# A change to a kernel

A Trainium2 kernel in raw Bass. Each change is traced through the code before it is run; then its result is given, and at the end why.

## The inputs

From the reference program:

~~~python
kernel_name = 'mk_xattn_ffn_d2_seqx_r4_6a32d1'
~~~

The reference program's inputs, by name, type and shape:

~~~text
x: float32 [2, 1024, 256]
ctx_1024: float32 [2, 154, 256]
fside_BxSxS2_0: float32 [2, 1024, 154]
mask_BxSxS2_ik0: int32 [2, 1024, 154]
L0_xattn_wq: float32 [256, 256]
L0_xattn_bq: float32 [256]
L0_xattn_wk: float32 [256, 256]
L0_xattn_bk: float32 [256]
L0_xattn_wv: float32 [256, 256]
L0_xattn_bv: float32 [256]
L0_xattn_wo: float32 [256, 256]
L0_xattn_bo: float32 [256]
L0_ffn_gate_w: float32 [8, 256]
L0_ffn_wg: float32 [8, 1024, 256]
L0_ffn_wu: float32 [8, 1024, 256]
L0_ffn_wd: float32 [8, 256, 1024]
L1_xattn_Wq: float32 [256, 256]
L1_xattn_bq: float32 [256]
L1_xattn_Wk: float32 [256, 256]
L1_xattn_bk: float32 [256]
L1_xattn_Wv: float32 [256, 256]
L1_xattn_bv: float32 [256]
L1_xattn_beta_risk: float32 []
L1_xattn_beta_prio: float32 []
L1_xattn_beta_impl: float32 []
L1_ffn_Wg: float32 [8, 256]
L1_ffn_W1: float32 [8, 256, 1024]
L1_ffn_W2: float32 [8, 512, 256]
~~~

## The kernel

This version passes the check below. Parts that the changes do not touch are left out, as marked.

~~~python
from contextlib import ExitStack
import concourse.bass as bass
from concourse import mybir
ALU = mybir.AluOpType
ACT = mybir.ActivationFunctionType
AX = mybir.AxisListType.X
F32, F16, BF16 = mybir.dt.float32, mybir.dt.float16, mybir.dt.bfloat16
I32, U32 = mybir.dt.int32, mybir.dt.uint32
P = 128
D = 256
KC = D // P
H = 16
DK = D // H
B = 2
E = 8
TOP = 2
N = 2048
NT = N // P
GT = 4
NG = NT // GT
GW = GT * P
SK = 154
KM = P
KR = SK - KM
QW = 32
VW = 2 * DK + 1
PENALTY = -1e30
BLK = 256
REGION = N + BLK
MAXBLK = N * TOP // BLK + E
AHEAD = MAXBLK + 2
TB_ROW, TB_PAD = 16, 48
TB_PACKED = 64
PACK = 32
CH = 1024
STAGES = 3
FAR = 1 << 20
EPS = 1e-5
class Chain:
    def __init__(self, eng, sem):
        self.eng, self.sem, self.n = eng, sem, 0
    def __call__(self, ins):
        self.n += 1
        ins.then_inc(self.sem, 1)
    def settle(self):
        self.eng.wait_ge(self.sem, self.n)
def two_layers(nc, a, out):
    with ExitStack() as ctx:
        def sb(name, shape, dt=F32):
            return ctx.enter_context(nc.sbuf_tensor(name, shape, dt))
        sems = {}
        def S(name):
            if name not in sems:
                sems[name] = ctx.enter_context(nc.semaphore(name))
            return sems[name]
        ps = ctx.enter_context(nc.psum_tensor("ps", [P, 8, 512], F32))
        psh = ps[:, :, :].bitcast(F16)
        psb = ps[:, :, :].bitcast(BF16)
        rows = nc.dram_tensor("rows", (E * REGION, 2 * D), F16, kind="Internal").ap()
        q_out = nc.dram_tensor("q_out", (NG, 2, D, GW), F16, kind="Internal").ap()
        k_out = nc.dram_tensor("k_out", (B, 2, D, SK), F16, kind="Internal").ap()
        meta = [nc.dram_tensor(f"meta{n}", (E * REGION, 2), F32, kind="Internal").ap() for n in range(2)]
        attended = nc.dram_tensor("attended", (N, D), F32, kind="Internal").ap()
        WS = 6144
# ... lines 65 to 71 left out
        def part(arena, at, shape, dt=F32, rows=P):
            size = 1
            for n in shape[1:]:
                size *= n
            width = size * (1 if dt in (F16, BF16) else 2)
            v = arena[0:rows, at:at + width]
            if dt != F16:
                v = v.bitcast(dt)
            if len(shape) > 2:
                names = "abcdef"[:len(shape) - 1]
                v = v.rearrange("p (" + " ".join(names) + ") -> p " + " ".join(names), **dict(zip(names[1:], shape[2:])))
            return v, at + width
# ... lines 84 to 125 left out
        betas = sb("betas", [P, 4])
        phi, keys_at = part(keys, 0, [P, NT, SK])
# ... lines 128 to 131 left out
        pen, _ = part(penalties, 0, [P, NT, SK], BF16)
# ... lines 133 to 156 left out
        e_ring, _ = part(expo, 0, [P, 4, GW])
        p_hi, at = part(probs, 0, [P, 20, GW], F16)
        p_lo, _ = part(probs, at, [P, 20, GW], F16)
# ... lines 160 to 170 left out
        q1T, _ = part(queries, 0, [P, KC, GW])
        passed, at = part(queries, 0, [1, AHEAD, E], rows=1)
        skipped, at = part(queries, at, [1, E], rows=1)
        row_of, at = part(queries, at, [1, AHEAD], rows=1)
        in_use, at = part(queries, at, [1, AHEAD], rows=1)
        first_block, at = part(queries, at, [1, E], rows=1)
        room, at = part(queries, at, [1, E], rows=1)
# ... lines 178 to 188 left out
        cumb = sb("cumb", [P, NG + 1, E], BF16)
        ohp = sb("ohp", [P, NT, TOP, E])
        posk = sb("posk", [P, GT, TOP])
        drop = sb("drop", [P, GT, TOP])
        slotf = sb("slotf", [P, NT, TOP])
        idxf = sb("idxf", [P, NT, TOP])
        oh = sb("oh", [P, NT, TOP, E])
        sent = sb("sent", [P, NT, TOP, 2])
        weight, token = sent[:, :, :, 0], sent[:, :, :, 1].bitcast(I32)
        nowhere = sb("nowhere", [P, 16, 2])
        carried = sb("carried", [P, 2, 2])
        slot_s = sb("slot_s", [P, NT, TOP], I32)
        cnt = sb("cnt", [P, E])
        over = sb("over", [P, E, 7])
        nblk = sb("nblk", [P, E])
        lem = sb("lem", [P, E, E])
        blk_end = sb("blk_end", [P, E])
        table = [sb("table0", [1, 96], I32), sb("table1", [1, 96], I32)]
        stage, _ = part(inbox, 0, [P, STAGES, CH])
        slot1, at = part(probs, 0, [P, 2, WS], F16)
        w_hl = [slot0, slot1]
        h_hi, at = part(probs, at, [P, 8, BLK], F16)
        h_lo, at = part(probs, at, [P, 8, BLK], F16)
        s_act, at = part(probs, at, [P, 2, 2 * BLK])
        x_raw, at = part(probs, at, [P, 2, 2 * D], F16)
        h32, keys_at = part(keys, keys_at, [P, 2, 2 * BLK])
        xbT, keys_at = part(keys, keys_at, [P, 2, KC, BLK], F16)
        yb, keys_at = part(keys, keys_at, [P, 2, D])
        class Layer:
            pass
        L = [Layer(), Layer()]
        for n, l in enumerate(L):
# ... lines 221 to 224 left out
            l.hc = l.I // P
            l.pairs = l.hc // 2
            l.meta, l.sums = meta[n], (attended, out)[n]
            l.cap = (N, N * TOP * 5 // 4 // E)[n]
            l.act = (ACT.Silu, ACT.Gelu)[n]
            l.gate_col = lambda kc, c, n=n: (kc * 1024 + c * P)
# ... lines 231 to 233 left out
        def q_bank(g):
            return 6 if g == 1 else 2
        def out_bank(g):
            return 2 if g == NG - 1 else 6
        L[0].chunks = [(a[w], 1024 * i, 2048 * n + 1024 * i) for n, w in enumerate(("wg", "wu", "wd")) for i in range(2)]
        L[1].chunks = [(a["W1"], 0, 0), (a["W1"], 1024, 1024), (a["W2"], 0, 2048)]
        def wait_counted(eng, sem, value):
            eng.wait_ge(sem, value)
            eng.sem_inc(S("counted"), 1)
        block = ctx.enter_context(nc.Block())
        @block.sync
        def _(sp):
# ... lines 246 to 252 left out
            def load_masks(g):
                b, q0 = g // 2, (g % 2) * GW
                sp.dma_start(mask_raw[:, :, :], a["mask"][g * GW:(g + 1) * GW, :].rearrange("(t p) s -> p t s", p=P)).then_inc(S("ld_mask"), 16)
                sp.dma_start(maskT_raw[:, :], a["maskT"][b, 0:KM, q0:q0 + GW]).then_inc(S("ld_mask"), 16)
                sp.dma_start(maskR_raw[0:KR, :], a["maskT"][b, KM:SK, q0:q0 + GW]).then_inc(S("ld_mask"), 16)
# ... lines 258 to 294 left out
            for g in (2, 3):
                sp.dma_start(x[:, g * GT:(g + 1) * GT, :],
                             a["x"][g * GW:(g + 1) * GW, :].rearrange("(t p) d -> p t d", p=P)).then_inc(S(f"ld_x{g}"), 16)
            for n in ("Wk", "Wv"):
                sp.dma_start(w_sb[n][:, :, :], a[n].rearrange("(k p) n -> p k n", p=P)).then_inc(S("ld_kv1"), 16)
# ... lines 300 to 313 left out
            for n in range(3):
                sp.dma_start(betas[:, n:n + 1], a["betas"][n].unsqueeze(0).broadcast_to([P, 1])).then_inc(S("ld_phi"), 16)
            sp.wait_ge(S("nowhere_set"), 1)
            sp.wait_ge(S("zeros_set"), 1)
            for l in L:
                sp.dma_start(l.meta.rearrange("(p b s) d -> p b (s d)", p=P, s=16),
                             nowhere[:, :, :].rearrange("p s d -> p (s d)").unsqueeze(1).broadcast_to([P, E * REGION // (P * 16), 32])).then_inc(S("meta_blank"), 16)
            def keep_rows(l, g, signal):
                sp.dma_start(l.sums[g * GW:(g + 1) * GW, :].rearrange("(t p) d -> p t d", p=P), x[:, g * GT:(g + 1) * GT, :]).then_inc(S(signal), 16)
            def added(l):
                total = sp.value_load(table[l.n][0:1, 8:9], min_val=1, max_val=MAXBLK)
                wait_counted(sp, S(l.r + "_added"), total + 1)
            def fetch(l, e, n):
                src, col, _ = l.chunks[n]
                k = len(l.chunks)
                if isinstance(e, int):
                    if e * k + n >= STAGES:
                        sp.wait_ge(S(f"w_ready{l.n}"), e * k + n - STAGES + 1)
                    w = src[e]
                else:
                    sp.wait_ge(S(f"w_ready{l.n}"), e * k + n - STAGES + 1)
                    w = src[bass.ds(e, 1), :, :].rearrange("e p n -> (e p) n")
                sp.dma_start(stage[:, n % STAGES, :], w[:, col:col + CH]).then_inc(S(f"staged{l.n}_{n}"), 16)
            def clear_padding(l):
                def clear(e, signal):
                    row = sp.value_load(table[l.n][0:1, bass.ds(e + TB_PAD, 1)], min_val=0, max_val=E * REGION - BLK)
                    sp.dma_start(rows[bass.ds(row, BLK), :].rearrange("(p s) d -> p (s d)", p=P),
                                 zeros[:, :].bitcast(F16)).then_inc(S(signal), 16)
                sp.wait_ge(S(l.r + "_table"), 1)
                clear(0, l.r + "_padded_first")
                with sp.Fori(1, E) as e:
                    clear(e, l.r + "_padded")
# ... lines 346 to 348 left out
            k0 = len(L[0].chunks)
            for n in range(STAGES):
                fetch(L[0], 0, n)
            for g in range(NG - 1):
                sp.wait_ge(S("a0_x"), 2 * (g + 1))
                keep_rows(L[0], g, "r0_kept")
            for n in range(STAGES, k0 + STAGES):
                fetch(L[0], n // k0, n % k0)
            sp.wait_ge(S("a0_st"), 20 * NG)
            sp.dma_start(phi[:, :, :], a["phi"].rearrange("(t p) s -> p t s", p=P)).then_inc(S("ld_phi"), 16)
            sp.wait_ge(S("a0_x"), 2 * NG)
            keep_rows(L[0], NG - 1, "r0_kept")
            clear_padding(L[0])
            for n in range(STAGES, k0):
                fetch(L[0], 1, n)
            with sp.Fori(2, E) as e:
                for n in range(k0):
                    fetch(L[0], e, n)
            sp.wait_ge(S("w_ready0"), E * k0)
            for e in range(2):
                for n in range(len(L[1].chunks)):
                    fetch(L[1], e, n)
                if e == 0:
                    added(L[0])
                    for g in range(NG):
                        sp.dma_start(x[:, g * GT:(g + 1) * GT, :],
                                     attended[g * GW:(g + 1) * GW, :].rearrange("(t p) d -> p t d", p=P)).then_inc(S(f"r0_x{g}"), 16)
            for g in range(NG):
                sp.wait_ge(S("a1_x"), GT * (g + 1))
                keep_rows(L[1], g, "r1_kept")
            clear_padding(L[1])
            with sp.Fori(2, E) as e:
                for n in range(len(L[1].chunks)):
                    fetch(L[1], e, n)
            sp.wait_ge(S("r1_kept"), 16 * NG)
            added(L[1])
        @block.gpsimd
        def _(pool):
# ... lines 387 to 397 left out
            ch(pool.memset(onesb[:, :], 1.0))
            ch(pool.iota(iota_i[:, :], pattern=[[1, AHEAD]], base=0, channel_multiplier=0))
            ch.settle()
            ch(pool.tensor_copy(iota[:, :], iota_i[:, :]))
            ch.settle()
            ch(pool.tensor_scalar(thr[:, :], iota8[:, 1:8], float(BLK), None, ALU.mult))
            ch(pool.memset(cumb[:, 0, :], 0.0))
            pool.memset(ctxR[:, :, :, :, :], 0.0).then_inc(S("v_blanks"), 1)
            ch(pool.memset(mean[:, :], 1.0 / D))
            ch(pool.memset(nowhere[:, :, 0], 0.0))
            pool.memset(nowhere[:, :, 1].bitcast(I32), FAR).then_inc(S("nowhere_set"), 1)
            pool.iota(token, pattern=[[P, NT], [0, TOP]], base=0, channel_multiplier=1).then_inc(S("tokens"), 1)
            ch.settle()
            pool.memset(edge[:, :, :].rearrange("p g t -> p (g t)").bitcast(F32), 0.0).then_inc(S("consts"), 1)
# ... lines 412 to 416 left out
            def spread_bias():
                pool.wait_ge(S("ld_bo"), 16)
                rest = bo_f
                for n in range(3):
                    ch(pool.tensor_copy(bo_p[n][:, :], rest[:, :]))
                    ch.settle()
                    if n < 2:
                        ch(pool.tensor_tensor(bo_r[:, :], rest[:, :], bo_p[n][:, :], ALU.subtract))
                        ch.settle()
                        rest = bo_r
                for n in range(3):
                    ch(pool.tensor_scalar(bo_p[n][:, :], bo_p[n][:, :], ident[:, n:n + 1], None, ALU.mult))
                ch.settle()
                ch(pool.tensor_tensor(bo_r[:, :], bo_p[0][:, :], bo_p[1][:, :], ALU.add))
# ... lines 431 to 443 left out
            def low_parts(l, e, slot, chunks):
                k = len(l.chunks)
                for n in chunks:
                    at = l.chunks[n][2]
                    pool.wait_ge(S(f"w_hi{l.n}"), e * k + n + 1)
                    pool.tensor_tensor(w_hl[slot][:, 1, at:at + CH], stage[:, n % STAGES, :], w_hl[slot][:, 0, at:at + CH],
                                       ALU.subtract).then_inc(S(f"w_ready{l.n}"), 1)
            def add_results(l, e):
                tb, r = table[l.n], l.r
                first = pool.value_load(tb[0:1, bass.ds(e, 1)], min_val=0, max_val=MAXBLK - 1)
                end = pool.value_load(tb[0:1, bass.ds(e + 1, 1)], min_val=1, max_val=MAXBLK)
                with pool.Fori(first, end) as g:
                    wait_counted(pool, S(r + "_y"), g + 2)
                    for hf in range(2):
                        pool.indirect_dma_start(
                            out=l.sums, out_offset=bass.IndirectOffsetOnAxis(ap=carried[:, hf, 1:2].bitcast(I32), axis=0),
                            in_=yb[:, hf, :], in_offset=None, bounds_check=N - 1, oob_is_err=False,
                            compute_op=ALU.add).then_inc(S(r + "_stored"), 16)
                    pool.wait_ge(S(r + "_stored"), g * 32 + 32)
                    pool.sem_inc(S(r + "_added"), 1)
            def rest_of_experts(l):
                pool.wait_ge(S(l.r + "_kept"), 16 * NG)
                pool.wait_ge(S(l.r + "_table"), 1)
                low_parts(l, 1, 1, range(len(l.chunks)))
                add_results(l, 0)
                with pool.Fori(0, E // 2 - 1) as pr:
                    for slot in range(2):
                        low_parts(l, pr * 2 + slot + 2, slot, range(len(l.chunks)))
                        add_results(l, pr * 2 + slot + 1)
                add_results(l, E - 1)
            def scatter(l, g):
                r = l.r
                pool.wait_ge(S(r + "_xp"), g + 1)
                pool.wait_ge(S(r + "_slot"), g + 1)
                for t in range(GT):
                    for k in range(TOP):
                        pool.indirect_dma_start(
                            out=rows, out_offset=bass.IndirectOffsetOnAxis(ap=slot_s[:, g * GT + t, k:k + 1], axis=0),
                            in_=xps[g % 2 if l.n else 0][:, t, :], in_offset=None, bounds_check=E * REGION - 1,
                            oob_is_err=False).then_inc(S(f"{r}_scattered{g % 2}"), 16)
            def scatter_weights(l, g):
                r = l.r
                if g == 0:
                    pool.wait_ge(S("meta_blank"), 32)
                    pool.wait_ge(S("tokens"), 1)
                for t in range(GT):
                    for k in range(TOP):
                        pool.indirect_dma_start(
                            out=l.meta, out_offset=bass.IndirectOffsetOnAxis(ap=slot_s[:, g * GT + t, k:k + 1], axis=0),
                            in_=sent[:, g * GT + t, k, :], in_offset=None, bounds_check=E * REGION - 1,
                            oob_is_err=False).then_inc(S(f"{r}_meta"), 16)
            def split_rows(g):
                if g:
                    pool.wait_ge(S(f"r0_scattered{(g - 1) % 2}"), 16 * GT * TOP * ((g + 1) // 2))
                for t in range(GT):
                    pool.wait_ge(S("r0_ln"), GT * g + t + 1)
                    ch(pool.tensor_copy(xp[:, t, 0:D], xln[:, t, :]))
                    ch.settle()
                    ins = pool.tensor_tensor(xp[:, t, D:2 * D], xln[:, t, :], xp[:, t, 0:D], ALU.subtract)
                    if t < GT - 1:
                        ch(ins)
                ins.then_inc(S("r0_xp"), 1)
            spread_bias()
            for g in range(NG):
                split_rows(g)
                if g == 1:
                    low_parts(L[0], 0, 0, range(0, STAGES))
                scatter(L[0], g)
                if g < 2:
                    scatter_weights(L[0], g)
                if g == 1:
                    low_parts(L[0], 0, 0, range(STAGES, 2 * STAGES))
            scatter_weights(L[0], 2)
            scatter_weights(L[0], 3)
            rest_of_experts(L[0])
            pool.wait_ge(S("ld_phi"), 64)
            ch(pool.tensor_tensor(betas[:, 3:4], betas[:, 0:1], betas[:, 1:2], ALU.add))
            ch.settle()
            ch(pool.tensor_tensor(betas[:, 3:4], betas[:, 3:4], betas[:, 2:3], ALU.subtract))
            ch.settle()
            pool.tensor_scalar(phi[:, :, :], phi[:, :, :], betas[:, 3:4], None, ALU.mult).then_inc(S("phi_set"), 1)
            low_parts(L[1], 0, 0, range(len(L[1].chunks)))
            for g in range(NG):
                scatter(L[1], g)
                if g < 2:
                    scatter_weights(L[1], g)
            scatter_weights(L[1], 2)
            scatter_weights(L[1], 3)
            rest_of_experts(L[1])
        @block.tensor
        def _(pe):
            def mm(o, l, r, start, stop, **kw):
                return pe.matmul(o, l, r, start=start, stop=stop, **kw)
            def project_keys(wn, bank):
                for b in range(B):
                    for oc in range(KC):
                        for kc in range(KC):
                            last = mm(ps[:, bank + b, oc * SK:(oc + 1) * SK], w_sb[wn][:, kc, oc * P:(oc + 1) * P], ctxT[:, b, kc, :], kc == 0, kc == 1)
                last.then_inc(S("kv_ps"), 1)
            def project_values(wn, bank):
                for b in range(B):
                    for kc in range(KC):
                        mm(ps[:, bank, b * D:(b + 1) * D], ctxT[:, b, kc, 0:KM], w_sb[wn][:, kc, :], kc == 0, kc == 1)
                    for kc in range(KC):
                        rest, rows_of = (ctxR[:, b, kc, :, :].rearrange("p a j -> p (a j)"), P) if wn == "wv" else (ctxT[:, b, kc, KM:SK], KR)
                        last = mm(ps[0:rows_of, bank + 1, b * D:(b + 1) * D], rest, w_sb[wn][:, kc, :], kc == 0, kc == 1)
                last.then_inc(S("kv_ps"), 1)
            def turn(c, g, src, bank=0, done=None):
                pe.wait_ge(S(c + "_ln"), done or g + 1)
                for kc in range(KC):
                    for t in range(GT):
                        last = pe.transpose(ps[:, bank + kc, t * P:(t + 1) * P], src[:, t, kc * P:(kc + 1) * P], ident[:, :])
                last.then_inc(S(c + "_xT_ps"), 1)
            def project_q(c, g, w, bank=2):
                pe.wait_ge(S(c + "_xT"), g + 1)
                for oc in range(KC):
                    for kc in range(KC):
                        last = mm(ps[:, bank + oc, :], w[:, kc, oc * P:(oc + 1) * P], xT[:, kc, :], kc == 0, kc == 1)
                last.then_inc(S(c + "_q_ps"), 1)
# ... lines 563 to 584 left out
            def turn_max(g):
                pe.wait_ge(S("a0_nm"), g + 1)
                if 1 <= g < NG - 1:
                    pe.wait_ge(S("a0_qlo"), KC * (g + 2))
                for t in range(GT):
                    last = pe.transpose(psb[QW:QW + 2 * H, 2, t * P:(t + 1) * P], nm[:, t, :], identb[:, :])
                last.then_inc(S("a0_mT_ps"), 1)
# ... lines 592 to 632 left out
            def turn_out(g, j):
                pe.wait_ge(S("a0_on"), 4 * g + 2 * j + 2)
                if j == 0 and g < NG - 1:
                    pe.wait_ge(S("a0_oev"), 4 * (g + 1))
                for t in range(2):
                    for kc in range(KC):
                        last = pe.transpose(ps[:, out_bank(g), t * D + kc * P:t * D + (kc + 1) * P], o_n[:, 2 * j + t, kc * P:(kc + 1) * P], ident[:, :])
                last.then_inc(S("a0_oT_ps"), 1)
# ... lines 641 to 653 left out
            def turn_rows(g, tiles, bank):
                pe.wait_ge(S("a0_x"), 2 * g + tiles.stop // 2)
                for kc in range(KC):
                    for t in tiles:
                        last = pe.transpose(ps[:, bank + kc, t * P:(t + 1) * P], x[:, g * GT + t, kc * P:(kc + 1) * P], ident[:, :])
                last.then_inc(S("r0_xT_ps"), 1)
            def route_rows(g, tiles, turned):
                pe.wait_ge(S("r0_xT"), turned)
                for t in tiles:
                    for kc in range(KC):
                        last = mm(ps[:, L[0].lg_bank(g), t * E:(t + 1) * E], xT[:, kc, t * P:(t + 1) * P], gate_c[:, kc, :], kc == 0, kc == 1)
                if tiles.stop == GT:
                    last.then_inc(S("r0_lg_ps"), 1)
            def route_logits(l, g):
                pe.wait_ge(S(l.r + "_xT"), g + 1)
                for t in range(GT):
                    for kc in range(KC):
                        last = mm(ps[:, l.lg_bank(g), t * E:(t + 1) * E], xTr[:, kc, t * P:(t + 1) * P], gate[l.n][:, kc, :], kc == 0, kc == 1)
                last.then_inc(S(l.r + "_lg_ps"), 1)
            def route_positions(l, g):
                pe.wait_ge(S(l.r + "_sel"), g + 1)
                o, sels = ps[:, l.pos_bank(g), 0:GT * E], selb[:, :, :].rearrange("p t e -> p (t e)")
                mm(o, earlier[:, :], sels, True, False)
                for n in range(1, GT):
                    mm(o[:, n * E:GT * E], onesb[:, :], sels[:, 0:(GT - n) * E], False, False)
                mm(o.rearrange("p (t e) -> p t e", e=E), onesb[:, :], cumb[:, g, :].unsqueeze(1).broadcast_to([P, GT, E]),
                   False, True).then_inc(S(l.r + "_pos_ps"), 1)
            def route_counts(l):
                pe.wait_ge(S(l.r + "_slot"), NG)
                mm(ps[:, l.pos_bank(NG - 1), 0:E], onesb[:, :], cumb[:, NG, :], True, True).then_inc(S(l.r + "_cnt_ps"), 1)
# ... lines 684 to 757 left out
            def experts(l):
                r, tb, pairs = l.r, table[l.n], l.pairs
                def turn_block(g):
                    pe.wait_ge(S(r + "_xraw"), g * 16 + 16)
                    for hf in range(2):
                        for part in range(4):
                            last = pe.transpose(psh[:, 6, part * BLK + hf * P:part * BLK + (hf + 1) * P],
                                                x_raw[:, hf, part * P:(part + 1) * P], identh[:, :])
                    last.then_inc(S(r + "_xbT_ps"), 1)
                def one_block(g, wh, wl, width):
                    pe.wait_ge(S(r + "_xbT"), g + 1)
                    for j in range(pairs):
                        pe.wait_ge(S(r + "_h32"), g * pairs + j + 1)
                        for which, col in enumerate((l.gate_col, l.up_col)):
                            for i in range(2):
                                o = ps[:, 2 * (j % 2) + which, i * BLK:i * BLK + width]
                                for kc in range(KC):
                                    at = col(kc, 2 * j + i)
                                    mm(o, wh[:, at:at + P], xbT[:, 0, kc, 0:width], kc == 0, False)
                                    mm(o, wh[:, at:at + P], xbT[:, 1, kc, 0:width], False, False)
                                    last = mm(o, wl[:, at:at + P], xbT[:, 0, kc, 0:width], False, kc == 1)
                            last.then_inc(S(r + "_gu_ps"), 1)
                    turn_block(g + 1)
                    pe.wait_ge(S(r + "_y"), g + 1)
                    for c in range(l.hc):
                        if c % 2 == 0:
                            pe.wait_ge(S(r + "_h"), g * pairs + c // 2 + 3)
                        at = l.down_at + c * D
                        for hf in range(width // P):
                            o, tk = ps[:, 4 + hf, 0:D], slice(hf * P, (hf + 1) * P)
                            mm(o, h_hi[:, c, tk], wh[:, at:at + D], c == 0, False)
                            mm(o, h_hi[:, c, tk], wl[:, at:at + D], False, False)
                            last = mm(o, h_lo[:, c, tk], wh[:, at:at + D], False, c == l.hc - 1)
                    last.then_inc(S(r + "_down"), 1)
                pe.sem_inc(S(r + "_xbT_ps"), 1)
                pe.sem_inc(S(r + "_down"), 1)
                pe.wait_ge(S(r + "_table"), 1)
                turn_block(0)
                with pe.Fori(0, E // 2) as pr:
                    for slot in range(2):
                        packed = pe.value_load(tb[0:1, bass.ds(pr * 2 + slot + TB_PACKED, 1)], min_val=0, max_val=PACK * 2 * PACK)
                        first, end, half = packed // (2 * PACK), packed // 2 % PACK, packed % 2
                        wait_counted(pe, S(f"w_ready{l.n}"), (pr * 2 + slot + 1) * len(l.chunks))
                        wh, wl = w_hl[slot][:, 0, :], w_hl[slot][:, 1, :]
                        with pe.Fori(first, end) as g:
                            with pe.If(g + half >= end):
                                one_block(g, wh, wl, P)
                            with pe.If(g + half < end):
                                one_block(g, wh, wl, BLK)
# ... lines 807 to 850 left out
        def _(act):
            def x_evac(c, g, dst, bank=0):
                act.wait_ge(S(c + "_xT_ps"), g + 1)
                act.copy(dst[:, :, :], ps[:, bank:bank + 2, :]).then_inc(S(c + "_xT"), 1)
            def q_parts(g):
                act.wait_ge(S("a0_q_ps"), g + 1)
                if g:
                    act.wait_ge(S("q_sent"), 32 * g)
                for oc in range(KC):
                    act.activation(q_hi[:, oc, :], ps[:, q_bank(g) + oc, :], ACT.Identity, bias=bcol["bq"][:, oc:oc + 1]).then_inc(S("a0_qhi"), 1)
            def gates(l, g):
                act.wait_ge(S(l.r + "_d"), g + 1)
                act.activation(ev[:, :], dv[:, :], ACT.Exp).then_inc(S(l.r + "_e"), 1)
            def high_part(l, e, slot, n):
                at = l.chunks[n][2]
                act.wait_ge(S(f"staged{l.n}_{n}"), (e + 1) * 16)
                act.copy(w_hl[slot][:, 0, at:at + CH], stage[:, n % STAGES, :]).then_inc(S(f"w_hi{l.n}"), 1)
            def normalise(c, g, done, tiles=range(GT)):
                act.wait_ge(S(c + "_nb"), done)
                for t in tiles:
                    n = g * GT + t
                    ins = act.activation(xln[:, t, :], x[:, n, :], ACT.Identity, bias=nb[c][:, n:n + 1], scale=ry[c][:, n:n + 1])
                    if c == "r0" or t == GT - 1:
                        ins.then_inc(S(c + "_ln"), 1)
            def normalise_rows(g):
                act.wait_ge(S("a0_xT_ps"), min(g + 3, NG))
                act.wait_ge(S("r0_xp"), g)
                normalise("r0", g, g + 1)
            def rows_turned(g, tiles, bank, turned):
                cols = slice(tiles.start * P, tiles.stop * P)
                act.wait_ge(S("r0_xT_ps"), turned)
                act.copy(xT[:, :, cols], ps[:, bank:bank + 2, cols]).then_inc(S("r0_xT"), 1)
            def out_turned(g, j):
                act.wait_ge(S("a0_oT_ps"), 2 * g + j + 1)
                if j:
                    act.wait_ge(S("a0_op_ps"), 2 * g + j)
                act.copy(oT[:, :, :], ps[:, out_bank(g), :]).then_inc(S("a0_oT"), 1)
            def low_outputs(g, t):
                n, at = 4 * g + t, 4 + 2 * (t % 2)
                act.wait_ge(S("a0_o_ps"), n + 1)
                if n:
                    act.wait_ge(S("a0_oev"), n)
                else:
                    act.wait_ge(S("k_sent"), 16 * KC * B)
                    act.wait_ge(S("bo_set"), 1)
                act.copy(o_lo[:, :, :, :], ps[:, at:at + 2, 0:8 * VW].rearrange("p b (h v) -> p b h v", v=VW)[:, :, :, DK + 1:VW]).then_inc(S("a0_olo"), 1)
            def maxima_turned(g):
                act.wait_ge(S("a0_mT_ps"), g + 1)
                act.copy(edge[QW:QW + 2 * H, g, :], psb[QW:QW + 2 * H, 2, 0:GW]).then_inc(S("a0_mT"), 1)
# ... lines 900 to 908 left out
            for g in range(NG):
                more = g + 1 < NG
                for u in range(21):
                    if u < 20:
                        act.wait_ge(S("a0_st"), 20 * g + u + 1)
                        if 20 * g + u >= 4:
                            act.wait_ge(S("a0_plo"), 20 * g + u - 3)
                        act.activation(e_ring[:, u % 4, :], ps[:, 4 + u % 2, :], ACT.Exp, scale=float(DK) ** -0.5).then_inc(S("a0_exp"), 1)
                    if u:
                        act.wait_ge(S("a0_exp"), 20 * g + u)
# ... lines 919 to 960 left out
            def experts(l):
                r, pairs = l.r, l.pairs
                act.sem_inc(S(r + "_y"), 1)
                act.sem_inc(S(r + "_added"), 1)
                act.wait_ge(S(r + "_table"), 1)
                tb = table[l.n]
                def load(g):
                    row = act.value_load(tb[0:1, bass.ds(g + TB_ROW, 1)], min_val=0, max_val=E * REGION - BLK)
                    act.dma_start(x_raw[:, :, :], rows[bass.ds(row, BLK), :].rearrange("(h p) d -> p h d", p=P)).then_inc(S(r + "_xraw"), 16)
                def load_carried(g):
                    row = act.value_load(tb[0:1, bass.ds(g + TB_ROW, 1)], min_val=0, max_val=E * REGION - BLK)
                    act.wait_ge(S(r + "_added"), g + 1)
                    act.dma_start(carried[:, :, :], l.meta[bass.ds(row, BLK), :].rearrange("(h p) d -> p h d", p=P)).then_inc(S(r + "_carried"), 16)
                def one_block(g, coming=None):
                    def split(step):
                        if coming:
                            for n in l.beside[step]:
                                high_part(l, *coming, n)
                    for j in range(pairs + 1):
                        n = g * pairs + j
                        if j < pairs:
                            act.wait_ge(S(r + "_h32"), n + 1)
                            act.wait_ge(S(r + "_gu_ps"), n * 2 + 1)
                            act.activation(s_act[:, j % 2, :], ps[:, 2 * (j % 2), :], l.act).then_inc(S(r + "_s"), 1)
                        if j:
                            act.wait_ge(S(r + "_h32"), n + 2)
                            act.copy(h_hi[:, 2 * j - 2:2 * j, :].rearrange("p c t -> p (c t)"), h32[:, (j - 1) % 2, :]).then_inc(S(r + "_hh"), 1)
                            split(j - 1)
                    act.wait_ge(S(r + "_xbT_ps"), g + 3)
                    load(g + 2)
                    load_carried(g)
                    act.wait_ge(S(r + "_down"), g + 2)
                    act.wait_ge(S(r + "_carried"), g * 16 + 16)
                    for hf in range(2):
                        ins = act.activation(yb[:, hf, :], ps[:, 4 + hf, 0:D], ACT.Identity, scale=carried[:, hf, 0:1])
                    ins.then_inc(S(r + "_y"), 1)
                    split(pairs)
                def blocks_of(e, coming=None):
                    first = act.value_load(tb[0:1, bass.ds(e, 1)], min_val=0, max_val=MAXBLK - 1)
                    end = act.value_load(tb[0:1, bass.ds(e + 1, 1)], min_val=1, max_val=MAXBLK)
                    if coming:
                        one_block(first, coming)
                        with act.If(end - first - 1):
                            with act.Fori(first + 1, end) as g:
                                one_block(g)
                    else:
                        with act.Fori(first, end) as g:
                            one_block(g)
                act.wait_ge(S(r + "_padded_first"), 16)
                for n in range(2):
                    act.wait_ge(S(f"{r}_scattered{n}"), 16 * NT * TOP // 2)
                load(0)
                act.wait_ge(S(r + "_padded"), 16 * (E - 1))
                act.wait_ge(S(r + "_xbT_ps"), 2)
                load(1)
                act.wait_ge(S(r + "_meta"), 16 * NT * TOP)
                with act.Fori(0, E // 2 - 1) as pr:
                    blocks_of(pr * 2, (pr * 2 + 1, 1))
                    blocks_of(pr * 2 + 1, (pr * 2 + 2, 0))
                blocks_of(E - 2, (E - 1, 1))
                blocks_of(E - 1)
                total = act.value_load(tb[0:1, 8:9], min_val=1, max_val=MAXBLK)
                wait_counted(act, S(r + "_xraw"), total * 16 + 32)
            experts(L[0])
            for n in range(len(L[1].chunks)):
                high_part(L[1], 0, 0, n)
            def queries_of(g):
                x_evac("a1", g, xT, 6)
                act.wait_ge(S("a1_q_ps"), g + 1)
                for oc in range(KC):
                    last = act.activation(q1T[:, oc, :], ps[:, 2 + oc, :], ACT.Identity, bias=bcol["Bq"][:, oc:oc + 1])
                last.then_inc(S("a1_q"), 1)
            queries_of(0)
# ... lines 1034 to 1050 left out
        def _(dve):
            ch = Chain(dve, S("dve_step"))
            def moments(c, t0, n):
                for t in range(n):
                    ch(dve.bn_stats(stats[:, t, :], x[:, t0 + t, :]))
                ch.settle()
                for t in range(n):
                    ch(dve.bn_aggr(mv[c][:, t0 + t, :], stats[:, t, :]))
                ch.settle()
# ... lines 1060 to 1075 left out
            def scale_and_shift(c, t0, n):
                ch(inverse_root(c, t0, n))
                ch.settle()
                dve.scalar_tensor_tensor(nb[c][:, t0:t0 + n], mv[c][:, t0:t0 + n, 0], -1.0, ry[c][:, t0:t0 + n],
                                         ALU.mult, ALU.mult).then_inc(S(c + "_nb"), 1)
            def layernorm(c, g, dst, roots):
                moments(c, g * GT, GT)
                inverse_root(c, g * GT, GT).then_inc(S(c + "_root"), 1)
                dve.wait_ge(S(c + "_root"), roots + 1)
                for t in range(GT):
                    n = g * GT + t
                    ins = dve.tensor_scalar(dst[:, t, :], x[:, n, :], mv[c][:, n, 0:1], ry[c][:, n:n + 1], ALU.subtract, ALU.mult)
                    if t < GT - 1:
                        ch(ins)
                ins.then_inc(S(c + "_ln"), 1)
# ... lines 1091 to 1118 left out
            def key_parts(b):
                for oc in range(KC):
                    kp, bk, kt = ps[:, 4 + b, oc * SK:(oc + 1) * SK], bcol["bk"][:, oc:oc + 1], k_parts[b]
                    ch(dve.tensor_scalar(kt[:, oc, 0, :], kp, bk, None, ALU.add))
                    ch.settle()
                    ins = dve.scalar_tensor_tensor(kt[:, oc, 1, :], kp, bk, kt[:, oc, 0, :], ALU.add, ALU.subtract)
                    if oc == 0:
                        ch(ins)
                ins.then_inc(S("k_split"), 1)
            def key_blocks(b, oc):
                hs = slice(8 * oc, 8 * oc + 8)
                ins = dve.tensor_tensor(k_blk[:, b, hs, :], k_parts[b][:, oc, 0, :].unsqueeze(1).broadcast_to([P, 8, SK]),
                                        head_of[:, :].unsqueeze(2).broadcast_to([P, 8, SK]), ALU.mult)
                if oc == KC - 1:
                    ins.then_inc(S("keys_set"), 1)
                else:
                    ch(ins)
# ... lines 1136 to 1166 left out
            def later_values():
                dve.wait_ge(S("kv_ps"), 4)
                for b in range(B):
                    ch(dve.tensor_tensor(v1m[:, b, :], ps[:, 6, b * D:(b + 1) * D], brow["Bv"][:, :], ALU.add))
                    ins = dve.tensor_tensor(v1r[0:KR, b, :], ps[0:KR, 7, b * D:(b + 1) * D], brow["Bv"][0:KR, :], ALU.add)
                    if b < B - 1:
                        ch(ins)
                ins.then_inc(S("kv_done"), 1)
            def q_low(g):
                for oc in range(KC):
                    dve.wait_ge(S("a0_qhi"), 2 * g + oc + 1)
                    if g and oc == 0:
                        dve.wait_ge(S("q_sent"), 32 * g)
                    dve.scalar_tensor_tensor(q_lo[:, oc, :], ps[:, q_bank(g) + oc, :], bcol["bq"][:, oc:oc + 1], q_hi[:, oc, :],
                                             ALU.add, ALU.subtract).then_inc(S("a0_qlo"), 1)
            def head_outputs(g, t):
                n, at = 4 * g + t, 4 + 2 * (t % 2)
                o = ps[:, at:at + 2, 0:8 * VW].rearrange("p b (h v) -> p b h v", v=VW)
                dve.wait_ge(S("a0_olo"), n + 1)
                if n:
                    dve.wait_ge(S("a0_on"), n)
                ch(dve.tensor_tensor(o_sum[:, :, :, :], o[:, :, :, 0:DK], o_lo[:, :, :, :], ALU.add))
                dve.reciprocal(rden[:, :, :], o[:, :, :, DK]).then_inc(S("a0_oev"), 1)
                dve.wait_ge(S("a0_oev"), n + 1)
                on = o_n[:, t, :].rearrange("p (h d) -> p h d", d=DK)
                dve.tensor_tensor(on, o_sum[:, :, :, :].rearrange("p b h d -> p (b h) d"),
                                  rden[:, :, :].rearrange("p b h -> p (b h)").unsqueeze(2).broadcast_to([P, H, DK]), ALU.mult).then_inc(S("a0_on"), 1)
            def maximum(g, n):
                t, h0, at = n // 3, (n % 3) * 6, 2 * (n % 2)
                dve.wait_ge(S("a0_s_ps"), 12 * g + n + 1)
                if n % 3 < 2:
                    v = ps[:, at:at + 2, 0:3 * SK].rearrange("p b (h s) -> p b h s", s=SK)
                    dve.tensor_reduce(mx[:, t, h0:h0 + 6].rearrange("p (b h) -> p b h", b=2), v, AX, ALU.max).then_inc(S("a0_mx"), 1)
                else:
                    ch(dve.tensor_reduce(mx[:, t, h0:h0 + 3], ps[:, at, 0:3 * SK].rearrange("p (h s) -> p h s", s=SK), AX, ALU.max))
                    dve.tensor_reduce(mx[:, t, h0 + 3:h0 + 4], ps[:, at + 1, 0:SK].unsqueeze(1), AX, ALU.max).then_inc(S("a0_mx"), 1)
            def negate(g):
                dve.wait_ge(S("a0_mx"), 12 * (g + 1))
                if g:
                    dve.wait_ge(S("a0_mT_ps"), g)
                ch(dve.tensor_scalar(nm[:, :, 0:H], mx[:, :, :], -1.0, None, ALU.mult))
                ch.settle()
                dve.scalar_tensor_tensor(nm[:, :, H:2 * H], mx[:, :, :], -1.0, nm[:, :, 0:H], ALU.mult, ALU.subtract).then_inc(S("a0_nm"), 1)
            def update(g, j):
                dve.wait_ge(S("a0_op_ps"), 2 * g + j + 1)
                n = 4 * g + 2 * j
                dve.tensor_tensor(x[:, n:n + 2, :], x[:, n:n + 2, :], ps[:, out_bank(g) + 1, :].rearrange("p (t d) -> p t d", t=2), ALU.add).then_inc(S("a0_x"), 1)
            def rows_to_send(g):
                if g >= 2:
                    dve.wait_ge(S(f"r1_scattered{g % 2}"), 16 * GT * TOP * (g // 2))
                dve.wait_ge(S("r1_ln"), g + 1)
                o = xps[g % 2]
                ch(dve.tensor_copy(o[:, :, 0:D], xlr[:, :, :]))
                ch.settle()
                dve.tensor_tensor(o[:, :, D:2 * D], xlr[:, :, :], o[:, :, 0:D], ALU.subtract).then_inc(S("r1_xp"), 1)
            def choose(l, g):
                r = l.r
# ... lines 1224 to 1274 left out
            def count(l):
# ... lines 1276 to 1309 left out
                ch(dve.scalar_tensor_tensor(tb[0:1, TB_PACKED:TB_PACKED + E], first_block[:, :], 2.0, room[:, :], ALU.mult, ALU.add))
                dve.tensor_tensor(tb[0:1, TB_ROW:TB_ROW + AHEAD], row_of[:, :], in_use[:, :], ALU.mult).then_inc(S(r + "_table"), 1)
            q_low(0)
            for n in range(12):
# ... lines 1314 to 1316 left out
            for g in range(NG):
# ... lines 1318 to 1320 left out
                for u in range(20):
                    dve.wait_ge(S("a0_phi"), 20 * g + u + 1)
                    dve.tensor_tensor(p_lo[:, u, :], e_ring[:, u % 4, :], p_hi[:, u, :], ALU.subtract).then_inc(S("a0_plo"), 1)
                    if more and u < 12:
                        maximum(g + 1, u)
                    if more and u == 12:
                        negate(g + 1)
                    if g == 0 and u in (1, 2):
                        dve.wait_ge(S(f"ld_x{u + 1}"), 16)
                        moments("a0", (u + 1) * GT, GT)
                    if g == 0 and u == 3:
# ... lines 1332 to 1336 left out
                    if g == 0 and u == 19:
                        dve.wait_ge(S("kv_ps"), 5)
                        dve.tensor_tensor(gate_c[:, :, :], gate[0][:, :, :], ps[:, 6, 0:E].unsqueeze(1).broadcast_to([P, KC, E]),
                                          ALU.subtract).then_inc(S("kv_done"), 1)
                    if g and u == 5:
                        update(g - 1, 0)
# ... lines 1343 to 1369 left out
            def experts(l):
                r, pairs = l.r, l.pairs
                dve.wait_ge(S(r + "_table"), 1)
                total = dve.value_load(table[l.n][0:1, 8:9], min_val=1, max_val=MAXBLK)
                dve.sem_inc(S(r + "_h"), 2)
                dve.sem_inc(S(r + "_h32"), 2)
                def turned(g):
                    dve.wait_ge(S(r + "_xbT_ps"), g + 2)
                    dve.tensor_copy(xbT[:, :, :, :].rearrange("p a b c -> p (a b c)"), psh[:, 6, :]).then_inc(S(r + "_xbT"), 1)
                turned(0)
                with dve.Fori(0, total) as g:
                    for j in range(pairs + 1):
                        n = g * pairs + j
                        if j < pairs:
                            dve.wait_ge(S(r + "_s"), n + 1)
                            dve.wait_ge(S(r + "_gu_ps"), n * 2 + 2)
                            dve.wait_ge(S(r + "_h"), n + 1)
                            dve.tensor_tensor(h32[:, j % 2, :], s_act[:, j % 2, :], ps[:, 2 * (j % 2) + 1, :], ALU.mult).then_inc(S(r + "_h32"), 1)
                        if j:
                            if j == 1:
                                dve.wait_ge(S(r + "_down"), g + 1)
                            dve.wait_ge(S(r + "_hh"), n)
                            dve.tensor_tensor(h_lo[:, 2 * j - 2:2 * j, :].rearrange("p c t -> p (c t)"), h32[:, (j - 1) % 2, :],
                                              h_hi[:, 2 * j - 2:2 * j, :].rearrange("p c t -> p (c t)"), ALU.subtract).then_inc(S(r + "_h"), 1)
                    turned(g + 1)
            experts(L[0])
            def rows_summed(g):
                dve.wait_ge(S(f"r0_x{g}"), 16)
                layernorm("a1", g, xln, g)
            rows_summed(0)
            dve.wait_ge(S("phi_set"), 1)
            for g in range(NG):
                dve.wait_ge(S("a1_s_ps"), g + 1)
                for j in range(2):
                    ch(dve.scalar_tensor_tensor(att[:, 2 * j:2 * j + 2, :], ps[:, 4 + j, 0:2 * SK].rearrange("p (t s) -> p t s", s=SK), float(D) ** -0.5,
                                                phi[:, g * GT + 2 * j:g * GT + 2 * j + 2, :], ALU.mult, ALU.add))
                ch.settle()
                ch(dve.tensor_reduce(mx1[:, :], att[:, :, :], AX, ALU.max))
                ch.settle()
                dve.tensor_scalar(mx1[:, :], mx1[:, :], -1.0, None, ALU.mult).then_inc(S("a1_nm"), 1)
                if g + 1 < NG:
                    rows_summed(g + 1)
# ... lines 1412 to 1434 left out
def kernel(**inputs):
# ... lines 1436 to 1439 left out
    def by_row_chunk(w):
        e, r, c = w.shape
        return w.reshape(e, r // P, P, c).transpose(0, 2, 1, 3).reshape(e, P, -1)
    def column(b):
        return b.reshape(KC, P).T
# ... lines 1445 to 1464 left out
    for name, v in laid.items():
        v = np.ascontiguousarray(v)
        arrays["in_" + name] = v
        a[name] = nc.dram_tensor("in_" + name, v.shape, mybir.dt.from_np(v.dtype), kind="ExternalInput").ap()
    out = nc.dram_tensor("out_x", (N, D), F32, kind="ExternalOutput").ap()
# ... lines 1470 to 1473 left out
~~~

## The check

Each version is built for the chip and then run in the instruction-level simulator with its race detector on. The run must end, and the outputs must be finite and agree with the reference within bounds. A version can fail by a data race, a semaphore race, a deadlock, NaN or inf, wrong values, a read of memory that it has not written, or a refusal by the build. The simulator fills memory that was never written with NaN and refuses most reads of bytes that still belong to an earlier tile. The race detector takes semaphore waits and drains, with what follows from them, as order. Queue order serves between TensorE's matmuls and transposes, except in the row-tile case below; on another engine it does not order a compute instruction's write after an earlier compute instruction's read, whatever the distance. It also counts as data races, when nothing orders them, two engines on one PSUM bank and 32-partition quadrant, reads included; two matmuls from different row tiles of one tiling mode into one bank and quadrant; and two Pool instructions in which different Q7 cores both read or both write the same 16 partitions, the cores being counted from each operand's start partition. A wait on an engine's compute instruction covers its earlier compute instructions. Most reads of SBUF or PSUM bytes last written under another tensor's name are refused, padding included.

## Change 1, to the kernel above

~~~diff
--- before.py
+++ after.py
@@ -196,7 +196,8 @@
         sent = sb("sent", [P, NT, TOP, 2])
         weight, token = sent[:, :, :, 0], sent[:, :, :, 1].bitcast(I32)
         nowhere = sb("nowhere", [P, 16, 2])
-        carried = sb("carried", [P, 2, 2])
+        carried = sb("carried", [P, AHEAD, 2, 2])
+        row_to = sb("row_to", [P, 2], I32)
         slot_s = sb("slot_s", [P, NT, TOP], I32)
         cnt = sb("cnt", [P, E])
         over = sb("over", [P, E, 7])
@@ -333,7 +334,7 @@
                 else:
                     sp.wait_ge(S(f"w_ready{l.n}"), e * k + n - STAGES + 1)
                     w = src[bass.ds(e, 1), :, :].rearrange("e p n -> (e p) n")
-                sp.dma_start(stage[:, n % STAGES, :], w[:, col:col + CH]).then_inc(S(f"staged{l.n}_{n}"), 16)
+                sp.dma_start(stage[:, n % STAGES, :], w[:, col:col + CH]).then_inc(S(f"staged_{n}"), 16)
             def clear_padding(l):
                 def clear(e, signal):
                     row = sp.value_load(table[l.n][0:1, bass.ds(e + TB_PAD, 1)], min_val=0, max_val=E * REGION - BLK)
@@ -372,7 +373,7 @@
                     added(L[0])
                     for g in range(NG):
                         sp.dma_start(x[:, g * GT:(g + 1) * GT, :],
-                                     attended[g * GW:(g + 1) * GW, :].rearrange("(t p) d -> p t d", p=P)).then_inc(S(f"r0_x{g}"), 16)
+                                     attended[g * GW:(g + 1) * GW, :].rearrange("(t p) d -> p t d", p=P)).then_inc(S(f"ld_x{g}"), 16)
             for g in range(NG):
                 sp.wait_ge(S("a1_x"), GT * (g + 1))
                 keep_rows(L[1], g, "r1_kept")
@@ -453,14 +454,24 @@
                 first = pool.value_load(tb[0:1, bass.ds(e, 1)], min_val=0, max_val=MAXBLK - 1)
                 end = pool.value_load(tb[0:1, bass.ds(e + 1, 1)], min_val=1, max_val=MAXBLK)
                 with pool.Fori(first, end) as g:
+                    wait_counted(pool, S(r + "_carried"), g * 16 + 16)
+                    pool.tensor_copy(row_to[:, :], carried[:, bass.ds(g, 1), :, 1].bitcast(I32).rearrange("p b h -> p (b h)")).then_inc(S(r + "_to"), 1)
+                    wait_counted(pool, S(r + "_to"), g + 1)
                     wait_counted(pool, S(r + "_y"), g + 2)
                     for hf in range(2):
                         pool.indirect_dma_start(
-                            out=l.sums, out_offset=bass.IndirectOffsetOnAxis(ap=carried[:, hf, 1:2].bitcast(I32), axis=0),
+                            out=l.sums, out_offset=bass.IndirectOffsetOnAxis(ap=row_to[:, hf:hf + 1], axis=0),
                             in_=yb[:, hf, :], in_offset=None, bounds_check=N - 1, oob_is_err=False,
                             compute_op=ALU.add).then_inc(S(r + "_stored"), 16)
                     pool.wait_ge(S(r + "_stored"), g * 32 + 32)
                     pool.sem_inc(S(r + "_added"), 1)
+            def scale_phi():
+                pool.wait_ge(S("ld_phi"), 64)
+                ch(pool.tensor_tensor(betas[:, 3:4], betas[:, 0:1], betas[:, 1:2], ALU.add))
+                ch.settle()
+                ch(pool.tensor_tensor(betas[:, 3:4], betas[:, 3:4], betas[:, 2:3], ALU.subtract))
+                ch.settle()
+                pool.tensor_scalar(phi[:, :, :], phi[:, :, :], betas[:, 3:4], None, ALU.mult).then_inc(S("phi_set"), 1)
             def rest_of_experts(l):
                 pool.wait_ge(S(l.r + "_kept"), 16 * NG)
                 pool.wait_ge(S(l.r + "_table"), 1)
@@ -470,6 +481,8 @@
                     for slot in range(2):
                         low_parts(l, pr * 2 + slot + 2, slot, range(len(l.chunks)))
                         add_results(l, pr * 2 + slot + 1)
+                if l.n == 0:
+                    scale_phi()
                 add_results(l, E - 1)
             def scatter(l, g):
                 r = l.r
@@ -516,12 +529,6 @@
             scatter_weights(L[0], 2)
             scatter_weights(L[0], 3)
             rest_of_experts(L[0])
-            pool.wait_ge(S("ld_phi"), 64)
-            ch(pool.tensor_tensor(betas[:, 3:4], betas[:, 0:1], betas[:, 1:2], ALU.add))
-            ch.settle()
-            ch(pool.tensor_tensor(betas[:, 3:4], betas[:, 3:4], betas[:, 2:3], ALU.subtract))
-            ch.settle()
-            pool.tensor_scalar(phi[:, :, :], phi[:, :, :], betas[:, 3:4], None, ALU.mult).then_inc(S("phi_set"), 1)
             low_parts(L[1], 0, 0, range(len(L[1].chunks)))
             for g in range(NG):
                 scatter(L[1], g)
@@ -863,7 +870,7 @@
                 act.activation(ev[:, :], dv[:, :], ACT.Exp).then_inc(S(l.r + "_e"), 1)
             def high_part(l, e, slot, n):
                 at = l.chunks[n][2]
-                act.wait_ge(S(f"staged{l.n}_{n}"), (e + 1) * 16)
+                act.wait_ge(S(f"staged_{n}"), (e + 1 + l.n * E) * 16)
                 act.copy(w_hl[slot][:, 0, at:at + CH], stage[:, n % STAGES, :]).then_inc(S(f"w_hi{l.n}"), 1)
             def normalise(c, g, done, tiles=range(GT)):
                 act.wait_ge(S(c + "_nb"), done)
@@ -969,8 +976,9 @@
                     act.dma_start(x_raw[:, :, :], rows[bass.ds(row, BLK), :].rearrange("(h p) d -> p h d", p=P)).then_inc(S(r + "_xraw"), 16)
                 def load_carried(g):
                     row = act.value_load(tb[0:1, bass.ds(g + TB_ROW, 1)], min_val=0, max_val=E * REGION - BLK)
-                    act.wait_ge(S(r + "_added"), g + 1)
-                    act.dma_start(carried[:, :, :], l.meta[bass.ds(row, BLK), :].rearrange("(h p) d -> p h d", p=P)).then_inc(S(r + "_carried"), 16)
+                    act.wait_ge(S(r + "_meta"), 16 * NT * TOP)
+                    act.dma_start(carried[:, bass.ds(g, 1), :, :].rearrange("p b h d -> p (b h) d"),
+                                  l.meta[bass.ds(row, BLK), :].rearrange("(h p) d -> p h d", p=P)).then_inc(S(r + "_carried"), 16)
                 def one_block(g, coming=None):
                     def split(step):
                         if coming:
@@ -986,13 +994,16 @@
                             act.wait_ge(S(r + "_h32"), n + 2)
                             act.copy(h_hi[:, 2 * j - 2:2 * j, :].rearrange("p c t -> p (c t)"), h32[:, (j - 1) % 2, :]).then_inc(S(r + "_hh"), 1)
                             split(j - 1)
+                        if j == pairs // 2:
+                            load_carried(g)
                     act.wait_ge(S(r + "_xbT_ps"), g + 3)
                     load(g + 2)
-                    load_carried(g)
                     act.wait_ge(S(r + "_down"), g + 2)
                     act.wait_ge(S(r + "_carried"), g * 16 + 16)
+                    wait_counted(act, S(r + "_added"), g + 1)
                     for hf in range(2):
-                        ins = act.activation(yb[:, hf, :], ps[:, 4 + hf, 0:D], ACT.Identity, scale=carried[:, hf, 0:1])
+                        ins = act.activation(yb[:, hf, :], ps[:, 4 + hf, 0:D], ACT.Identity,
+                                             scale=carried[:, bass.ds(g, 1), hf, 0:1].rearrange("p b d -> p (b d)"))
                     ins.then_inc(S(r + "_y"), 1)
                     split(pairs)
                 def blocks_of(e, coming=None):
@@ -1013,7 +1024,6 @@
                 act.wait_ge(S(r + "_padded"), 16 * (E - 1))
                 act.wait_ge(S(r + "_xbT_ps"), 2)
                 load(1)
-                act.wait_ge(S(r + "_meta"), 16 * NT * TOP)
                 with act.Fori(0, E // 2 - 1) as pr:
                     blocks_of(pr * 2, (pr * 2 + 1, 1))
                     blocks_of(pr * 2 + 1, (pr * 2 + 2, 0))
@@ -1394,7 +1404,7 @@
                     turned(g + 1)
             experts(L[0])
             def rows_summed(g):
-                dve.wait_ge(S(f"r0_x{g}"), 16)
+                dve.wait_ge(S(f"ld_x{g}"), 32)
                 layernorm("a1", g, xln, g)
             rows_summed(0)
             dve.wait_ge(S("phi_set"), 1)
~~~

### Trace

1. The hunks, in order.
   - `carried` grows to `[P, AHEAD, 2, 2]`, and `row_to` `[P, 2]` I32 is new.
   - `fetch` signals `staged_{n}` for both layers.
   - The reload of `x` from `attended` signals `ld_x{g}` instead of `r0_x{g}`.
   - `add_results` waits for `_carried`, copies the indices to `row_to`, waits for `_to`, then scatters by `row_to`.
   - `scale_phi` moves before `add_results(l, E - 1)` of layer 0.
   - `high_part` waits for `staged_{n}` at `(e + 1 + l.n * E) * 16`.
   - `load_carried` writes slot g, waits for `_meta` and no longer for `_added`; it is called at `j == pairs // 2`.
   - `one_block` waits for `_added` before writing `yb`; its scale reads slot g.
   - The `_meta` wait before the block loops goes away.
   - `rows_summed` waits for `ld_x{g}` at 32.

2. Shapes. MAXBLK = 2048·2/256 + 8 = 24, so AHEAD = 26. `carried` goes from 16 to 416 bytes per partition and `row_to` adds 8. The total cannot be formed because allocations are left out; the growth is small. Blocks run from 0 to at most 23, so `bass.ds(g, 1)` stays inside 26 slots. The DMA destination `[P,1,2,2]` folds to `[P,2,2]`, matching the source `(h p) d -> p h d` with h = 2.

3. Is slot g written before each read? `act.dma_start(carried[:, bass.ds(g, 1)...` adds 16 to `_carried`. ACT waits for `g * 16 + 16` before the scale read, and Pool waits for the same value before `tensor_copy`. At g = 0 the value is 16, at g = 5 it is 96, at g = 23 it is 384. ACT waits for each load within its block, so only one such load is in flight and no later load's partial increments can fill the count. That meets the Trainium skill's DMA warning about two transfers in flight on one semaphore.

4. Is the call reached once per block? L0's chunk layout gives four pairs and L1's gives two, so j = 2 and j = 1 lie inside `range(pairs + 1)`. One call per block follows.

5. Is `l.meta` complete when it is read? `load_carried` now waits for 16·16·2 = 512. Each `scatter_weights` adds 8·16 = 128, and four make 512. Pool issues all four before `rest_of_experts(l)`, so Pool waits on no expert block of that layer first. The first scatter waits for `meta_blank` at 32, so padding rows are set too. Did the removed early wait protect anything else? The weight scatters read `sent` and `slot_s`, which are separate tensors rewritten only for layer 1, after layer 0's blocks have all passed this wait.

6. `row_to`. Pool writes it with `tensor_copy(...).then_inc(S(r + "_to"), 1)` and waits for g + 1 before the indirect DMAs: 1 at g = 0, 6 at g = 5. Does the next copy overwrite indices still being read? Each trip ends on `_stored` at `g * 32 + 32`, both DMAs complete, before the next trip. The int32 values are tokens up to 2047 or FAR = 1048576, all below 2^24, so even an fp32 conversion is exact. Source and destination are SBUF starting at partition 0, so each Q7 core keeps its own partitions. The source view is `[P,1,2]` with step 2, folded to `[P,2]`.

7. Can `yb` be overwritten while the scatter reads it? The old order came from `_added` in `load_carried`. Now `wait_counted(act, S(r + "_added"), g + 1)` stands directly before the activations. ACT's initial increment gives 1 for g = 0; for g = 1 the value 2 needs Pool's block 0, whose increment follows `_stored` 32. The write is ordered.

8. Is there a cycle? Pool runs `low_parts(1)`, then `add_results(0)`. Expert 1's high parts are all issued in expert 0's first block, in layer 0 the last in `split(pairs)` after that block's `yb`. Block 0 needs only the initial `_added`; block 1 needs Pool's block 0, whose inputs ACT has by then supplied. For expert 7's first block ACT needs expert 6's last addition, which Pool makes before `scale_phi`. No cycle appears.

9. Layer 1 reuses `carried[:, 0]`. Can its load meet layer 0's readers? ACT waits for `r1_meta` 512. Pool issues those scatters after layer 0's last `add_results`, whose copy was awaited through `_to`, and after `r0_y`, which covers ACT's scale reads. The reuse is ordered.

10. Shared `staged_{n}`. Layer 0 adds 16 per expert: 128 after eight. Layer 1 waits for (0+1+8)·16 = 144 at e = 0, 208 at e = 4, 256 at e = 7. SP starts layer 1 only after `w_ready0` reaches 48, so every layer 0 stage was consumed and its waits passed. Indices 3 to 5 belong to layer 0 only. No foreign increment can meet a wait.

11. `ld_x{g}` at 32. For g = 2 and 3 the printed first load adds 16, DVE waits for 16 on it, and the reload brings 32. SP issues the reload after `added(L[0])`, long after that first wait. For g = 0 and 1 the first loads are in left-out lines; whether each adds exactly 16 cannot be checked. Nothing printed contradicts it.

12. `scale_phi`. Its `ld_phi` wait of 64 is three `betas` loads plus `phi`, all issued by SP before the remaining experts' fetches. It is called outside `pool.Fori`, so `ch` counts each step once. Could `phi` overlap live expert buffers? `h32`, `xbT` and `yb` are cut from `keys_at`, after `phi`. DVE reads `phi` only after `phi_set`. The move is safe.

13. The scale operand: `carried[:, bass.ds(g, 1), hf, 0:1]` folds to `[P,1]` in SBUF, a per-partition pointer operand, which the Trainium skill's ScalarE page allows. It does not say whether a register-held address is encodable there, so this stays the least certain operand. The element is 4-byte aligned in every slot.

14. Weighing. No printed line yields a race, a cycle or a wrong count. The riskiest change is the `yb` write once `load_carried` gave up `_added`; `wait_counted(act, S(r + "_added"), g + 1)` closes it. The residual doubts are the hidden first loads of `ld_x0` and `ld_x1` and the indexed scale. The forecast is a pass.

Verdict before the run: it passes the check (chance of passing: 77 in 100).

### Result

The version passed the check. It also gave the right result on a Trainium2 chip.

## Why change 1 passed

A near version failed with a data race:

~~~text
RaceCondition: Single-core race (core 0)
READ(row_to) without proper synchronization with prior op WRITE(row_to) which is Pool instruction #159, but this READ is only synchronized with Pool instructions through #155.
Prior Instruction I-817 :  PL TensorCopy out=[dt.int32@row_to_set:[[2, 128], [1, 2]]] in=[dt.int32@carried_set:R[Pool_tmp_824][[104, 128], [2, 2]]]  update:S[pool_step]++1
[cut]
~~~

From that version to this one:

~~~diff
--- before.py
+++ after.py
@@ -335,5 +335,5 @@
                     sp.wait_ge(S(f"w_ready{l.n}"), e * k + n - STAGES + 1)
                     w = src[bass.ds(e, 1), :, :].rearrange("e p n -> (e p) n")
-                sp.dma_start(stage[:, n % STAGES, :], w[:, col:col + CH]).then_inc(S(f"staged{l.n}_{n}"), 16)
+                sp.dma_start(stage[:, n % STAGES, :], w[:, col:col + CH]).then_inc(S(f"staged_{n}"), 16)
             def clear_padding(l):
                 def clear(e, signal):
@@ -374,5 +374,5 @@
                     for g in range(NG):
                         sp.dma_start(x[:, g * GT:(g + 1) * GT, :],
-                                     attended[g * GW:(g + 1) * GW, :].rearrange("(t p) d -> p t d", p=P)).then_inc(S(f"r0_x{g}"), 16)
+                                     attended[g * GW:(g + 1) * GW, :].rearrange("(t p) d -> p t d", p=P)).then_inc(S(f"ld_x{g}"), 16)
             for g in range(NG):
                 sp.wait_ge(S("a1_x"), GT * (g + 1))
@@ -456,5 +456,6 @@
                 with pool.Fori(first, end) as g:
                     wait_counted(pool, S(r + "_carried"), g * 16 + 16)
-                    ch(pool.tensor_copy(row_to[:, :], carried[:, bass.ds(g, 1), :, 1].bitcast(I32).rearrange("p b h -> p (b h)")))
+                    pool.tensor_copy(row_to[:, :], carried[:, bass.ds(g, 1), :, 1].bitcast(I32).rearrange("p b h -> p (b h)")).then_inc(S(r + "_to"), 1)
+                    wait_counted(pool, S(r + "_to"), g + 1)
                     wait_counted(pool, S(r + "_y"), g + 2)
                     for hf in range(2):
@@ -870,5 +871,5 @@
             def high_part(l, e, slot, n):
                 at = l.chunks[n][2]
-                act.wait_ge(S(f"staged{l.n}_{n}"), (e + 1) * 16)
+                act.wait_ge(S(f"staged_{n}"), (e + 1 + l.n * E) * 16)
                 act.copy(w_hl[slot][:, 0, at:at + CH], stage[:, n % STAGES, :]).then_inc(S(f"w_hi{l.n}"), 1)
             def normalise(c, g, done, tiles=range(GT)):
@@ -1404,5 +1405,5 @@
             experts(L[0])
             def rows_summed(g):
-                dve.wait_ge(S(f"r0_x{g}"), 16)
+                dve.wait_ge(S(f"ld_x{g}"), 32)
                 layernorm("a1", g, xln, g)
             rows_summed(0)
~~~

The easiest place to break is `row_to`. Pool writes it with `tensor_copy`, and the offset operand `ap=row_to[:, hf:hf + 1]` reads it a moment later on the same engine. The passing version puts `.then_inc(S(r + "_to"), 1)` on the copy and `wait_counted(pool, S(r + "_to"), g + 1)` before the DMAs.

In the near version the copy only went through `ch(...)`. The message shows that as `update:S[pool_step]++1`, and nothing waited on it before the DMAs. The next wait, `_y` at g + 2, comes from ACT, and none of ACT's printed waits covers this block's copy. Hence the write is Pool #159 while the read is ordered only through #155. The reading instruction is cut from the message; the only printed read of `row_to` is the indirect DMA's offset.

The rule: a Pool instruction's completion orders only what waits for it or for a later Pool compute instruction, or what follows from such a wait or from an explicit drain. It comes from the Trainium skill's GPSIMD page (consecutive Pool instructions are no barrier between the cores) and from the message.

The first kernel needed no such wait. It took the offsets straight from `carried`, and ACT's `_carried` wait ordered that load before `_y`. The near version on a chip: not run.

The trace in hindsight. The forecast was right. Step 6 decided it: it closes the copy-to-DMA order with the `_to` wait at g + 1 and the reuse with `_stored`. Step 14 nevertheless ranks `yb` as the riskiest change; the near run broke at `row_to`. 

Step 4 rests on the left-out `l.I`, step 8 on the left-out `l.beside`, and step 5 on left-out lines for when `sent` and `slot_s` are rewritten. The pass, on simulator and chip, settles step 13's doubt about the register-indexed scale, and shows that step 11's hidden first loads of `ld_x0` and `ld_x1` fit a count of 32.

To carry over. When a change stages indirect-DMA offsets through a Pool copy, check that Pool waits on the copy's increment or a later Pool compute instruction's, or makes an explicit drain, before the DMA is issued; an increment that nobody waits on, or a wait on another engine that does not itself follow the copy, orders nothing.
